# A change to a kernel

A Trainium2 kernel in raw Bass. Each change is traced through the code before it is run; then its result is given, and at the end why.

## The inputs

From the reference program:

~~~python
kernel_name = 'mk_flamingo_gated_d4_seqx_r4_97f1f4'
~~~

The reference program's inputs, by name, type and shape:

~~~text
x: float32 [2, 1024, 256]
ctx_1024: float32 [2, 77, 256]
mask_Bx1x1xS2_fk0: float32 [2, 1, 1, 77]
mask_BxS2_bf1: bool [2, 77]
mask_BxS2_bk0: bool [2, 77]
g_xattn: float32 [4]
g_ffn: float32 [4]
L0_xattn_Wq: float32 [256, 256]
L0_xattn_bq: float32 [256]
L0_xattn_Wk: float32 [256, 256]
L0_xattn_bk: float32 [256]
L0_xattn_Wv: float32 [256, 256]
L0_xattn_bv: float32 [256]
L0_xattn_Wo: float32 [256, 256]
L0_xattn_bo: float32 [256]
L0_ffn_routing_token: float32 [256]
L0_ffn_light_gamma: float32 [256]
L0_ffn_light_w1: float32 [256, 128]
L0_ffn_light_b1: float32 [128]
L0_ffn_light_w2: float32 [128, 256]
L0_ffn_light_b2: float32 [256]
L0_ffn_heavy_gamma: float32 [256]
L0_ffn_heavy_w1: float32 [256, 1024]
L0_ffn_heavy_b1: float32 [1024]
L0_ffn_heavy_w2: float32 [1024, 256]
L0_ffn_heavy_b2: float32 [256]
L1_xattn_g_x: float32 [256]
L1_xattn_b_x: float32 [256]
L1_xattn_g_l: float32 [256]
L1_xattn_b_l: float32 [256]
L1_xattn_Wq: float32 [256, 1024]
L1_xattn_Wkv: float32 [256, 2048]
L1_xattn_Wout: float32 [1024, 256]
L1_xattn_g_o: float32 [256]
L1_xattn_b_o: float32 [256]
L1_ffn_w1: float32 [1024, 256]
L1_ffn_conv_w: float32 [1024, 1, 3]
L1_ffn_conv_b: float32 [1024]
L1_ffn_w2: float32 [256, 1024]
L2_xattn_Wq: float32 [256, 256]
L2_xattn_bq: float32 [256]
L2_xattn_Wk: float32 [256, 256]
L2_xattn_bk: float32 [256]
L2_xattn_Wv: float32 [256, 256]
L2_xattn_bv: float32 [256]
L2_xattn_Wo: float32 [256, 256]
L2_xattn_bo: float32 [256]
L2_ffn_wg: float32 [8, 256]
L2_ffn_bg: float32 [8]
L2_ffn_Wgate: float32 [8, 1024, 256]
L2_ffn_Wup: float32 [8, 1024, 256]
L2_ffn_Wdown: float32 [8, 256, 1024]
L3_xattn_ln_x_g: float32 [256]
L3_xattn_ln_x_b: float32 [256]
L3_xattn_ln_l_g: float32 [256]
L3_xattn_ln_l_b: float32 [256]
L3_xattn_q_gamma: float32 [64]
L3_xattn_k_gamma: float32 [64]
L3_xattn_W_q: float32 [256, 256]
L3_xattn_W_kv: float32 [256, 512]
L3_xattn_W_out: float32 [256, 256]
L3_xattn_b_out: float32 [256]
L3_ffn_ln1_w: float32 [256]
L3_ffn_ln1_b: float32 [256]
L3_ffn_w_qkv: float32 [256, 768]
L3_ffn_w_proj: float32 [256, 256]
L3_ffn_ln2_w: float32 [256]
L3_ffn_ln2_b: float32 [256]
L3_ffn_gate_w: float32 [256, 8]
L3_ffn_gate_b: float32 [8]
L3_ffn_w1: float32 [8, 256, 1024]
L3_ffn_w2: float32 [8, 1024, 256]
~~~

## The kernel

This version passes the check below. Parts that the changes do not touch are left out, as marked.

~~~python
from collections import deque
from contextlib import ExitStack
import concourse.bass as bass
from concourse import mybir
import numpy as np
P = 128
B, S, D = 2, 1024, 256
TOK = B * S
KD = D // P
NT = S // P
TT = TOK // P
CH = 512
NC = TOK // CH
CT = CH // P
# ... lines 15 to 22 left out
EPS = 1e-5
# ... lines 24 to 31 left out
    def add(self, ins):
        self.n += 1
        ins.then_inc(self.sem, 1)
    def wait(self, passed=None):
        if passed is None:
            self.eng.wait_ge(self.sem, self.base + self.n)
        else:
            pause(self.eng, self.sem, self.base + self.n, passed)
# ... lines 40 to 48 left out
class Consts:
    def __init__(self, nc):
        self.nc, self.taken = nc, []
    def semaphore(self, name):
# ... lines 53 to 72 left out
def setup(nc, ctx, io):
    c = Consts(nc)
    def sb(name, shape, dt=F32):
        return ctx.enter_context(nc.sbuf_tensor(name, shape, dt))
# ... lines 77 to 89 left out
    for top in (1, 2):
        io[f"slots_in{top}"] = nc.dram_tensor(f"slots_in{top}", (slot_units(top) * P, ROW), F32, kind="Internal").ap()
    io["rows_out"] = nc.dram_tensor("rows_out", (2 * TOK + slot_units(2) * P, D), F32, kind="Internal").ap()
# ... lines 93 to 122 left out
def norm_stats(nc, dve, step, x, stats, mv, n, parts=P):
# ... lines 124 to 128 left out
def norm_apply(nc, dve, step, out, x, mv, rstd, std, n, parts=P):
# ... lines 130 to 135 left out
def plan_cross(units):
    events = []
    rings, slots = deque((4 + i, None) for i in range(3)), deque((i, None) for i in range(4))
    acts = dves = 0
    def job(kind, *at, pool=rings):
        nonlocal acts
        bank, freed = pool.popleft()
        acts += 1
        events.append(("job", bank, freed, acts, kind, *at))
        pool.append((bank, ("act", acts)))
    def maxima(u, step):
        nonlocal dves
        (a, freed_a), (b, freed_b) = rings.popleft(), rings.popleft()
        events.append(("max", (a, b), (freed_a, freed_b), u, step))
        rings.extend([(a, ("dve", dves + 1)), (b, ("dve", dves + 2))])
        dves += 2
# ... lines 152 to 215 left out
def cross16(nc, c, name, x_in, w, gate, ctx_t, mask=None, to_clear=()):
# ... lines 217 to 224 left out
    with ExitStack() as ctx:
        def sb(n, shape, dt=F32):
            return ctx.enter_context(nc.sbuf_tensor(f"{name}_{n}", shape, dt))
        slots = ctx.enter_context(nc.psum_tensor(f"{name}_slots", [P, 4, 512], F32))
        ring = ctx.enter_context(nc.psum_tensor(f"{name}_ring", [P, 3, 512], F32))
        pv = ctx.enter_context(nc.psum_tensor(f"{name}_pv", [P, CH], F32))
# ... lines 231 to 235 left out
        size, lean, power = sb("size", [P, NC, CT]), sb("lean", [P, NC, CT]), sb("power", [P, CT])
# ... lines 237 to 243 left out
        W = sb("W", [P, 4, 4, P])
# ... lines 245 to 261 left out
        def _(sp):
# ... lines 263 to 268 left out
            if mask is not None:
                sp.dma_start(mask_in[:], mask.rearrange("b n -> (b n)").unsqueeze(0)).then_inc(s["mask_loaded"], 16)
# ... lines 271 to 273 left out
            sp.dma_start(bv[:], w["bv"].unsqueeze(0)).then_inc(s["v_loaded"], 16)
# ... lines 275 to 280 left out
            for rows, spare in to_clear:
                sp.wait_ge(s["out_added"], CT)
                sp.dma_start(rows[:, 0:D].rearrange("(n p) d -> p n d", p=P),
                             c.zeros[:].unsqueeze(1).broadcast_to([P, rows.shape[0] // P, D])).then_inc(c.cleared, 16)
                sp.dma_start(rows[:, D:], spare).then_inc(c.cleared, 16)
        @block.gpsimd
        def _(pool):
# ... lines 288 to 294 left out
            pool.memset(W[:], 0.0).then_inc(s["W_set"], 1)
# ... lines 296 to 312 left out
            def scale(u):
# ... lines 314 to 328 left out
        def _(pe):
# ... lines 330 to 353 left out
            def project(out, u):
                n, q = divmod(u, QUADS)
                pe.wait_ge(s["q_loaded"], 16)
                pe.wait_ge(s["job_done"], done_by("xt", n, KD - 1))
# ... lines 358 to 360 left out
            def maxima(banks, u, step):
                n, q = divmod(u, QUADS)
                b = n // 2
                if step == 0:
                    pe.wait_ge(s["keys_low"], 1)
                    pe.wait_ge(s["low_ready"], u + 1)
                for t in range(4):
                    for e in range(2):
                        j = 2 * step + e
                        rows = slice(32 * j, 32 * j + 32)
                        last = nc.tensor.matmul(bank_of(banks[e])[:, t * P:t * P + SC], Qb[u % QS][rows, t * P:(t + 1) * P], Kb[rows, q, b * SC:b * SC + SC],
                                                start=True, stop=True, tile_position=(32 * j, 0))
                last.then_inc(s["max_psum"], 1)
# ... lines 374 to 442 left out
        def _(act):
            def normalise(n):
                act.wait_ge(s["size_ready"], n + 1)
                if n >= 2:
                    act.wait_ge(s["job_psum"], done_by("xt", n - 2, KD - 1))
# ... lines 448 to 476 left out
            def keep_sums(u):
# ... lines 478 to 480 left out
                nc.scalar.activation(raw[u % 2][:], pv[:], ACT.Copy).then_inc(s["raw_ready"], 1)
# ... lines 482 to 491 left out
        def _(dve):
# ... lines 493 to 508 left out
            def maxima(banks, seen, u, st):
                if seen == 1:
                    dve.wait_ge(s["W_set"], 1)
                dve.wait_ge(s["max_psum"], seen)
                for e in range(2):
                    j = 2 * st + e
                    nc.vector.tensor_reduce(W[:, u % 4, :, 32 * j + 16:32 * j + 17], bank_of(banks[e]).rearrange("p (t n) -> p t n", t=4)[:, :, 0:SC],
                                            AX.X, ALU.max).then_inc(s["bank_done"], 1)
                if st == 1:
                    dve.wait_ge(s["bank_done"], e_done[u])
                    dve.sem_inc(s["mx_ready"], 1)
# ... lines 520 to 525 left out
            def divide(part, u):
# ... lines 527 to 536 left out
                nc.vector.transpose(rsum[:], inv[:].unsqueeze(2).broadcast_to([P, CH // 32, 32])).then_inc(s["rsum_ready"], 1)
# ... lines 538 to 563 left out
def plan_self(units, steps):
    events = []
# ... lines 566 to 569 left out
    def job(kind, *at, pool=rings):
        nonlocal acts
        bank, freed = pool.popleft()
        acts += 1
        events.append(("job", bank, freed, acts, kind, *at))
        pool.append((bank, ("act", acts)))
    def maxima(u, ks):
        nonlocal dves
        for k in ks:
            (a, freed_a), (b, freed_b) = rings.popleft(), rings.popleft()
            events.append(("max", (a, b), (freed_a, freed_b), dves, u, k))
            rings.extend([(a, ("dve", dves + 1)), (b, ("dve", dves + 2))])
            dves += 2
# ... lines 583 to 666 left out
def self16(nc, c, name, w, ln):
# ... lines 668 to 678 left out
    with ExitStack() as ctx:
        def sb(n, shape, dt=F32):
            return ctx.enter_context(nc.sbuf_tensor(f"{name}_{n}", shape, dt))
        slots = ctx.enter_context(nc.psum_tensor(f"{name}_slots", [P, 4, 512], F32))
        ring = ctx.enter_context(nc.psum_tensor(f"{name}_ring", [P, 3, 512], F32))
        pv = ctx.enter_context(nc.psum_tensor(f"{name}_pv", [P, CH], F32))
# ... lines 685 to 690 left out
        power = sb("power", [P, CT])
# ... lines 692 to 698 left out
        W = sb("W", [P, 2, 4, P])
# ... lines 700 to 714 left out
        def _(sp):
            sp.dma_start(lnw[:], ln).then_inc(s["ln_loaded"], 16)
# ... lines 717 to 722 left out
        def _(pool):
            step = Tally(pool, s["pool_step"])
            step.add(pool.memset(power[:], -0.5))
            pool.memset(W[:], 0.0).then_inc(s["rows_set"], 1)
            step.wait()
            def norm(n):
# ... lines 729 to 737 left out
                if n >= 2:
                    pool.wait_ge(s["size_ready"], n + 1)
                    pool.wait_ge(s["job_done"], done_by("xt", n - 2, KD - 1))
# ... lines 741 to 778 left out
            def scale(u):
# ... lines 780 to 794 left out
        def _(pe):
# ... lines 796 to 803 left out
            def project(kind, out, g, lo, wide):
                b, q = divmod(g, QUADS)
                pe.wait_ge(s["q_loaded" if kind == "q" else "k_loaded"], 16)
                pe.wait_ge(s["job_done"], done_by("xt", 2 * b + lo // CH, KD - 1))
# ... lines 808 to 811 left out
            def project_values(out, b, t, n):
                pe.wait_ge(s["v_loaded"], 16)
                pe.wait_ge(s["job_done"], done_by("xt", 2 * b + t // CT, KD - 1))
# ... lines 815 to 819 left out
            def maxima(banks, u, k):
                b, g, h = parts_of(u)
                pe.wait_ge(s["low_ready"], max(low_at["q", g, h], low_at["k", g, k % 2]))
                at, keys = h * CH + k // 4 * P, slice(k % 2 * CH, k % 2 * CH + CH)
                for e in range(2):
                    j = 2 * (k // 2 % 2) + e
                    rows = slice(32 * j, 32 * j + 32)
                    last = nc.tensor.matmul(bank_of(banks[e]), Qb[g % 2][rows, at:at + P], Kb[g % 2][rows, keys], start=True, stop=True, tile_position=(32 * j, 0))
                last.then_inc(s["max_psum"], 1)
# ... lines 829 to 901 left out
        def _(act):
# ... lines 903 to 907 left out
            def evacuate(ps, m, kind, at):
                act.wait_ge(s["job_psum"], m)
                if kind == "xt":
                    n, k = at
                    if n == 0 and k == 0:
                        act.wait_ge(s["ln_loaded"], 16)
# ... lines 914 to 935 left out
            def keep_sums(u):
# ... lines 937 to 939 left out
                nc.scalar.activation(raw[u % 2][:], pv[:], ACT.Copy).then_inc(s["raw_ready"], 1)
# ... lines 941 to 950 left out
        def _(dve):
            step, div = Tally(dve, s["dve_step"]), Tally(dve, s["div_step"])
            def norm(n):
# ... lines 954 to 958 left out
                for t in range(CT):
                    ins = nc.vector.bn_aggr(mv[:, n, t, :], stats[:, t, :])
# ... lines 961 to 964 left out
            def maxima(banks, seen, k):
                dve.wait_ge(s["max_psum"], seen)
                for e in range(2):
                    col = k // 4 * 4 + 2 * (k // 2 % 2) + e
                    nc.vector.tensor_reduce(halves[:, k % 2, col:col + 1], bank_of(banks[e]), AX.X, ALU.max).then_inc(s["bank_done"], 1)
            def turn(out, dves, u):
# ... lines 971 to 975 left out
                nc.vector.tensor_tensor(W[:, u % 2, :, :].rearrange("p t (j d) -> p t j d", d=32)[:, :, :, 16],
# ... lines 977 to 984 left out
            def divide(part, u):
                r = raw[u % 2]
                if part == 0:
# ... lines 988 to 995 left out
                nc.vector.transpose(rsum[:], inv[:].unsqueeze(2).broadcast_to([P, CH // 32, 32])).then_inc(s["rsum_ready"], 1)
# ... lines 997 to 1004 left out
            for e in plan:
                if e[0] == "norm":
                    norm(e[1])
                elif e[0] == "max":
                    seen += 1
                    maxima(e[1], seen, e[5])
                elif e[0] == "turn":
                    turn(bank_of(e[1]), e[3], e[4])
                elif e[0] == "part":
                    divide(*e[1:])
                elif e[0] in ("out", "late"):
                    outs += 1
                    add_out(bank_of(e[1]), e[3], outs, *e[4:])
def plan64(pairs, rms):
# ... lines 1019 to 1025 stand in the diff
        nonlocal slot
        events.append((kind, slot, *at))
        slot += 1
    def maxima(n):
        nonlocal ring, n_max, n_turn
        for at, k, after in waiting[:n]:
            events.append(("max", ring, at, k, n_max))
            ring, n_max = ring + 2, n_max + 1
            if after is not None:
                events.append(("tops", n_turn, at, *after))
# ... lines 1036 to 1041 stand in the diff
        del ready[:n]
    def sums(at, h):
        nonlocal ring
        events.append(("sums", ring, at, h))
        ring += 1
    def steps(at, ts, after):
        ks = [k for t in ts for k in (2 * t, 2 * t + 1)] + [2 * NT + t // 4 for t in ts[::4]]
        return [(at, k, after if k == ks[-1] else None) for k in ks]
# ... lines 1050 to 1076 stand in the diff
        for h in range(2):
            last = (at, 0) if h else (at - 1, 1)
# ... lines 1079 to 1089 stand in the diff
                    sums(*last)
                if rms and h == 0 and g == 2 and more:
                    events.append(("low", None, at + 1))
                if h == 0 and more:
                    for kind in jobs.get((g, 0), ()):
                        job(kind, at + 1)
                        if g == 0 and left > 0:
                            maxima(1)
                            left -= 1
                if g == 0:
# ... lines 1100 to 1111 stand in the diff
                if h == 0 and more:
                    if g == 1 and rms:
                        events.append(("root", None, at + 1))
                    for kind in jobs.get((g, 1), ()):
                        job(kind, at + 1)
# ... lines 1117 to 1129 stand in the diff
                    events.append(("norm", None, 2 + h))
                if g == 2 and 1 <= at <= 2:
                    events.append(("bias", None, 2 * at - 2 + h))
        assert not waiting and not ready
# ... lines 1134 to 1137 left out
    job("wo", *end)
    close(*end)
    return events
def cross64(nc, c, name, w_qkv, w_o, gate, ctx_in, mask, mask_t, ln, rms=None, out_ln=None, out_b=None, x_copy=None):
# ... lines 1142 to 1145 left out
    HALF = S // 2
# ... lines 1147 to 1149 left out
    plan = plan64(PAIRS, rms is not None)
    jobs = [e for e in plan if e[0] in ("cx", "xt", "q", "k", "c", "qs", "ks", "cs", "v")]
# ... lines 1152 to 1158 left out
    with ExitStack() as ctx:
        def sb(n, shape, dt=F32):
            return ctx.enter_context(nc.sbuf_tensor(f"{name}_{n}", shape, dt))
# ... lines 1162 to 1164 left out
        pv = ctx.enter_context(nc.psum_tensor(f"{name}_pv", [P, HALF], F32))
        s2 = [slots[:, 2 * i:2 * i + 2, :].rearrange("p a n -> p (a n)") for i in range(2)]
        acc = sb("acc", [P, TT, D])
# ... lines 1168 to 1171 left out
        power = sb("power", [P, S // 32])
# ... lines 1173 to 1181 left out
        ones_b, ident_b = sb("ones_b", [P, P], BF16), sb("ident_b", [P, P], BF16)
        tops, top = sb("tops", [P, 2 * NT, 3]), sb("top", [P, 2 * NT])
        W = sb("W", [P, 2 * NT, 64], BF16)
# ... lines 1185 to 1189 left out
        mask_in, mask_col = sb("mask_in", [1, B * SC], U8), sb("mask_col", [SC, B], U8)
        mrow, mcol = sb("mrow", [P, B, 4, SC], BF16), sb("mcol", [P, B])
        ob = sb("ob", [P, D])
# ... lines 1193 to 1200 stand in the diff
            raw_in, sq = [[sb(f"{n}{j}", [P, wide]) for j, wide in enumerate((S, S, CW))] for n in ("raw_in", "sq")]
            root = sb("root", [P, (2 * S + CW) // 32])
            root_at = [slice(0, S // 32), slice(S // 32, 2 * S // 32), slice(2 * S // 32, (2 * S + CW) // 32)]
            rest.append((gam, rms))
        n_rest, rows_total = 16 * len(rest), 8 if rms is not None else 7
        names = ("c_loaded ln_loaded rest_loaded mask_loaded rows_set mrow_ready gates_ready w_loaded0 w_loaded1 cx_ready "
                 "cvar_ready csize_ready var_ready size_ready pool_step xn_ready proj_done slot_done0 slot_done1 q_ready k_ready kc_ready qb_ready kb_ready kcb_ready "
                 "max_psum ring_done top_ready turn_step w_ready turn_psum score_psum value_done pool_added raw_ready sums_ready div_step root_turned root_ready root_step "
                 "wo_psum acc_ready close_step ovar_ready olean_ready acc_normed bias_added scaled dve_step")
        s = {n: c.semaphore(f"{name}_{n}") for n in names.split()}
        out_ready = [c.semaphore(f"{name}_out_ready{i}") for i in range(NC)]
# ... lines 1212 to 1224 left out
        def _(sp):
# ... lines 1226 to 1228 left out
            sp.dma_start(lnw[:], ln).then_inc(s["ln_loaded"], 16)
            load_w(0)
            sp.dma_start(mask_in[:], mask.rearrange("b n -> (b n)").unsqueeze(0)).then_inc(s["mask_loaded"], 16)
            sp.dma_start(mask_col[:], mask_t).then_inc(s["mask_loaded"], 16)
            for dst, src in rest:
                sp.dma_start(dst[:], src).then_inc(s["rest_loaded"], 16)
# ... lines 1235 to 1238 left out
            if x_copy is not None:
                for n in range(NC):
                    sp.wait_ge(out_ready[n], 1)
                    sp.dma_start(tiles_of(x_copy, n * CH, CT), x[:, n * CT:(n + 1) * CT, :]).then_inc(c.base_stored, 16)
        @block.gpsimd
        def _(pool):
# ... lines 1245 to 1247 left out
            pool.memset(ones_b[:], 1.0).then_inc(s["rows_set"], 1)
            pool.memset(W[:], 0.0).then_inc(s["rows_set"], 1)
            pool.tensor_copy(ident_b[:], c.ident[:]).then_inc(s["rows_set"], 1)
            if rms is not None:
                pool.memset(sq[2][:], 0.0).then_inc(s["rows_set"], 1)
# ... lines 1253 to 1261 stand in the diff
                return pool.tensor_scalar(to, to, -1.0, None, ALU.mult)
            def norm(n):
                pool.wait_ge(s["var_ready"], n + 1)
                step.add(pool.tensor_scalar(size[:, n, :], mv[:, n, :, 1], 1.0 + EPS, EPS * EPS, ALU.mult, ALU.add))
                step.wait()
                step.add(pool.tensor_tensor(size[:, n, :], size[:, n, :], power[:, 0:CT], ALU.pow))
                step.wait()
                lean_out(lean[:, n, :], mv[:, n, :, 0], size[:, n, :]).then_inc(s["size_ready"], 1)
            def set_gates():
                pool.wait_ge(s["rest_loaded"], n_rest)
                pool.tensor_scalar(ob[:], ob[:], c.gates[:, gate:gate + 1], None, ALU.mult).then_inc(s["gates_ready"], 1)
                if out_ln is not None:
                    pool.tensor_scalar(og[:], og[:], c.gates[:, gate:gate + 1], None, ALU.mult).then_inc(s["gates_ready"], 1)
            def add_bias(n):
                pool.wait_ge(s["gates_ready"], 2 if out_ln is not None else 1)
                pool.wait_ge(s["xn_ready"], n + 1)
                chunk = x[:, n * CT:(n + 1) * CT, :]
# ... lines 1279 to 1293 stand in the diff
                pool.tensor_tensor(chunk, chunk, part, ALU.add).then_inc(out_ready[n], 1)
            for e in plan:
                if e[0] == "bias":
                    add_bias(e[2])
# ... lines 1298 to 1303 stand in the diff
                    pool.tensor_tensor(csize[:], csize[:], power[0:SC, 0:B], ALU.pow).then_inc(s["csize_ready"], 1)
                elif e[0] == "norm":
# ... lines 1306 to 1321 left out
                        ins = nc.gpsimd.tensor_tensor(added[h][:], added[h][:], probs[:, n % PROBS, :, :], ALU.add)
                    ins.then_inc(s["pool_added"], 1)
# ... lines 1324 to 1329 stand in the diff
                for k in range(KD):
                    for b in range(B):
# ... lines 1332 to 1340 left out
            def project(kind, m, at):
                out = slot_free(pe, m)
                b, wi = at // PAIRS, w[at % 2]
                if kind == "q":
                    pe.wait_ge(s[f"w_loaded{at % 2}"], 16 * (at // 2) + 16)
                    if at % PAIRS == 0:
                        for h in range(2):
                            slot_used(pe, slot_of["xt", 2 * b + h])
# ... lines 1349 to 1412 left out
            def score(m, at, h, kt):
                i = at % 2
                if h == 0 and kt == 0:
                    if rms is None:
# ... lines 1417 to 1431 left out
                for e in range(2):
                    d = slice(64 * e, 64 * e + 64)
                    last = nc.tensor.matmul(out[:, e * HALF:(e + 1) * HALF], ones_b[d, :], shift[i][d, h * HALF:(h + 1) * HALF],
                                            start=False, stop=True, tile_position=(64 * e, 0))
                last.then_inc(s["score_psum"], 1)
            def value(at, h, kt):
# ... lines 1438 to 1446 left out
                for e in range(2):
                    last = nc.tensor.matmul(pv[64 * e:64 * e + 64, :], V[i][:, kt, 64 * e:64 * e + 64], probs[:, n % PROBS, e, :],
# ... lines 1449 to 1464 left out
            for e in plan:
# ... lines 1466 to 1471 left out
                elif e[0] == "turn":
                    m, n, at, lo, hi = e[1:]
# ... lines 1474 to 1479 stand in the diff
                    turn_context(e[1])
                elif e[0] == "xt":
# ... lines 1482 to 1487 left out
        def _(act):
            act.wait_ge(s["rows_set"], rows_total)
            def normalise(n):
                if n >= 2:
                    act.wait_ge(s["proj_done"], projected["xt", n - 2])
                act.wait_ge(s["size_ready"], n + 1)
                for t in range(CT):
# ... lines 1495 to 1501 stand in the diff
                        ins = nc.scalar.activation(cT[:, k, b * SC:(b + 1) * SC], s2[m % 2][:, k * CH + b * P:k * CH + b * P + SC], ACT.Identity,
# ... lines 1503 to 1508 stand in the diff
                                               bias=lnw[:, k, 1:2], scale=lnw[:, k, 0:1])
                ins.then_inc(slot_done[m % 2], 1)
            def evacuate(kind, m, at):
                ps, i = s2[m % 2], at % 2
                act.wait_ge(s["proj_done"], projected[kind, at])
                if rms is not None and kind in ("q", "k", "c"):
# ... lines 1515 to 1517 left out
                    ins = nc.scalar.activation(sq[j][:, cols], ps[:, cols], ACT.Square, scale=0.125)
                    if kind == "c":
                        ins = nc.scalar.activation(V[i][0:SC, NT, :], ps[0:SC, CH:CH + P], ACT.Copy)
                elif kind == "q":
                    nc.scalar.activation(Qb[i][:], ps, ACT.Copy, scale=0.125).then_inc(s["qb_ready"], 1)
                    ins = nc.scalar.activation(Q[i][:], ps, ACT.Copy, scale=0.125)
# ... lines 1524 to 1544 left out
                act.wait_ge(s["kc_ready"], at + 1)
                nc.scalar.activation(Kb[i][:, S:n_keys], K[i][:, S:n_keys], ACT.Copy).then_inc(s["kcb_ready"], 1)
            def close(n):
# ... lines 1548 to 1555 stand in the diff
                if n >= PROBS:
                    act.wait_ge(s["value_done"], n - PROBS + 1)
                    act.wait_ge(s["pool_added"], added_after(n - PROBS))
                p = probs[:, n % PROBS, :, :].rearrange("p e n -> p (e n)")
                if kt == NT:
# ... lines 1561 to 1563 left out
                    ins = nc.scalar.activation(p, s2[m % 2], ACT.Exp, bias=mcol[:, b:b + 1])
# ... lines 1565 to 1567 left out
            for e in plan:
# ... lines 1569 to 1579 left out
                elif e[0] == "xt":
# ... lines 1581 to 1590 left out
        def _(dve):
            step, turn_step, div = Tally(dve, s["dve_step"]), Tally(dve, s["turn_step"]), Tally(dve, s["div_step"])
            root_step, closing = Tally(dve, s["root_step"]), Tally(dve, s["close_step"])
            step.add(nc.vector.memset(mcol[:], -1e30))
            step.add(nc.vector.memset(mrow[:], 0.0))
            def context_norm():
# ... lines 1597 to 1600 left out
                for b in range(B):
                    ins = nc.vector.bn_aggr(cmv[:, b, :], cstats[:, b, :])
# ... lines 1603 to 1608 left out
            def masks():
                dve.wait_ge(s["mask_loaded"], 32)
                step.wait()
                for e in range(2):
                    ins = nc.vector.tensor_scalar(mrow[64 * e:64 * e + 1], mask_in[:].rearrange("p (b n) -> p b n", b=B).unsqueeze(2).broadcast_to([1, B, 4, SC]),
# ... lines 1614 to 1658 left out
            def turn(n, at, lo, hi, used):
                tiles = [a.rearrange("p (e t) k -> p e t k", e=2)[:, :, lo:hi, :] for a in (tops[:], W[:])]
# ... lines 1661 to 1669 left out
            def keep_raw(at, h):
# ... lines 1671 to 1674 left out
                nc.vector.tensor_copy(raw[h][:], pv[:]).then_inc(s["raw_ready"], 1)
            def divide(u, at, h):
# ... lines 1677 to 1685 left out
                div.add(nc.vector.transpose(bank, inv[:].unsqueeze(2).broadcast_to([P, HALF // 32, 32])))
# ... lines 1687 to 1691 left out
            def add_out(m, at, h):
                b, pair = divmod(at, PAIRS)
                dve.wait_ge(s["wo_psum"], 2 * at + h + 1)
                a = acc[:, b * NT + h * HT:b * NT + (h + 1) * HT, :].rearrange("p t d -> p (t d)")
# ... lines 1696 to 1700 left out
            def close(n, m):
                chunk, part = x[:, n * CT:(n + 1) * CT, :], acc[:, n * CT:(n + 1) * CT, :]
                slot_used(dve, m)
                if out_ln is None:
                    dve.wait_ge(s["bias_added"], n + 1)
# ... lines 1706 to 1725 stand in the diff
                if e[0] == "cnorm":
                    context_norm()
                elif e[0] == "norm":
# ... lines 1729 to 1788 left out
def ffn0(nc, c, name, gate, io):
# ... lines 1790 to 1799 left out
    with ExitStack() as ctx:
        def sb(n, shape, dt=F32):
            return ctx.enter_context(nc.sbuf_tensor(f"{name}_{n}", shape, dt))
# ... lines 1803 to 1806 left out
        tok, gam = sb("tok", [P, D]), sb("gam", [P, KD, 2])
# ... lines 1808 to 1815 left out
        top, lift, least, part = sb("top", [P, B]), sb("lift", [P, B]), sb("least", [P, B, NT]), sb("part", [P, B])
# ... lines 1817 to 1832 left out
        def _(sp):
            sp.dma_start(gam[:], io["l0_gammas"]).then_inc(s["gam_loaded"], 16)
# ... lines 1835 to 1843 left out
        def _(pool):
# ... lines 1845 to 1863 left out
            def scale_weights():
                pool.wait_ge(s["gam_loaded"], 16)
                pool.wait_ge(s["w1_loaded"], 32)
                for k in range(KD):
                    pool.tensor_scalar(w1l[:, k, :], w1l[:, k, :], gam[:, k, 0:1], None, ALU.mult).then_inc(s["w1_scaled"], 1)
                    pool.tensor_scalar(w1h[:, k, :], w1h[:, k, :], gam[:, k, 1:2], None, ALU.mult).then_inc(s["w1_scaled"], 1)
            def set_rest():
# ... lines 1871 to 1882 left out
                for n in range(NC):
                    chunk = x[:, n * CT:(n + 1) * CT, :]
                    pool.wait_ge(s["xn_ready"], n + 1)
                    pool.tensor_tensor(chunk, chunk, b2l[:].unsqueeze(1).broadcast_to([P, CT, D]), ALU.add).then_inc(s["biased"], 1)
            def light(n):
                chunk = x[:, n * CT:(n + 1) * CT, :]
                pool.wait_ge(s["biased"], n + 1)
                pool.wait_ge(s["light_kept"], n + 1)
                pool.tensor_tensor(chunk, chunk, yl[n % 2][:], ALU.add).then_inc(s["light_added"], 1)
            def heavy(n):
                chunk = yh[:, n * CT:(n + 1) * CT, :]
                pool.wait_ge(s["heavy_kept"], n + 1)
                pool.tensor_tensor(chunk, chunk, b2h[:].unsqueeze(1).broadcast_to([P, CT, D]), ALU.add).then_inc(s["heavy_added"], 1)
            for e in plan:
# ... lines 1897 to 1906 left out
                elif e[0] == "centre" and e[1]:
                    pool.wait_ge(s["total_ready"], e[1])
                    pool.tensor_tensor(half[:], total[:], up[:, 0:B], ALU.pow).then_inc(s["half_ready"], 1)
        @block.tensor
        def _(pe):
# ... lines 1912 to 1957 left out
            def add_up(n):
                pe.wait_ge(s["part_ready"], n + 1)
                nc.tensor.matmul(sums[:, 0:B], c.ones[:], part[:], start=True, stop=True).then_inc(s["sum_ready"], 1)
# ... lines 1961 to 1987 left out
        def _(act):
# ... lines 1989 to 1998 left out
            def gelu(n, i):
# ... lines 2000 to 2003 left out
                nc.scalar.activation(dst, hid[:, (n * H + i) % 2, :], ACT.Gelu, bias=b1[:, i:i + 1]).then_inc(s["act_done"], 1)
            def light(n):
# ... lines 2006 to 2008 left out
                nc.scalar.activation(yl[n % 2][:].rearrange("p t d -> p (t d)"), out[:].rearrange("p t d -> p (t d)"), ACT.Copy,
                                     scale=gate_col).then_inc(s["light_kept"], 1)
            def heavy(n):
                act.wait_ge(s["heavy_psum"], n + 1)
                nc.scalar.activation(yh[:, n * CT:(n + 1) * CT, :].rearrange("p t d -> p (t d)"), out[:].rearrange("p t d -> p (t d)"), ACT.Copy,
                                     scale=gate_col).then_inc(s["heavy_kept"], 1)
# ... lines 2015 to 2043 left out
        def _(dve):
# ... lines 2045 to 2097 left out
            def add_round(j, i, n):
# ... lines 2099 to 2106 left out
                nc.vector.scalar_tensor_tensor(least[:], now.broadcast_to([P, B, NT]), ONE_K, ex[:, :, 0:NT], ALU.mult, ALU.min).then_inc(s["least_ready"], 1)
                dve.wait_ge(s["least_ready"], n + 1)
                nc.vector.tensor_reduce(part[:], least[:], AX.X, ALU.add).then_inc(s["part_ready"], 1)
# ... lines 2110 to 2146 left out
            def close(n):
# ... lines 2148 to 2154 left out
                ins.then_inc(s["out_ready"], 1)
# ... lines 2156 to 2198 left out
def ffn1(nc, c, name, gate, io):
# ... lines 2200 to 2207 left out
    with ExitStack() as ctx:
        def sb(n, shape, dt=F32):
            return ctx.enter_context(nc.sbuf_tensor(f"{name}_{n}", shape, dt))
        x, xn, xq = c.x, sb("xn", [P, 2, CT, D]), sb("xq", [P, KD, TOK], BF16)
        stats, mv, power = sb("stats", [P, CT, 6]), sb("mv", [P, NC, CT, 2]), sb("power", [P, CT])
        size, lean = sb("size", [P, NC, CT]), sb("lean", [P, NC, CT])
        top, scale, step_size = sb("top", [P, CT]), sb("scale", [P, CT]), sb("step_size", [P, TT])
        w = [sb("w1", [P, KD * DH]), sb("w2", [P, MH * D])]
        wt = [sb("w1t", [P, KD, DH], BF16), sb("w2t", [P, MH, D], BF16)]
        part, mean, unit = sb("part", [P, 2]), sb("mean", [P, 2]), sb("unit", [P, 2])
# ... lines 2218 to 2225 left out
        def ps(n, shape):
            return ctx.enter_context(nc.psum_tensor(f"{name}_{n}", shape, F32))
# ... lines 2228 to 2272 left out
        def _(pe):
            def total(i):
# ... lines 2275 to 2277 left out
                nc.tensor.matmul(rows[:, i, 0:1], c.ones[:], part[:, i:i + 1], start=True, stop=True).then_inc(s["total_psum"], 1)
# ... lines 2279 to 2381 left out
        def _(act):
# ... lines 2383 to 2396 left out
            def keep_steps(n):
                act.wait_ge(s["mean_ready"], 1)
                act.wait_ge(s["step_psum"], n + 1)
                nc.scalar.activation(row[:, n * CH:(n + 1) * CH], rows[:, n % 2, :], ACT.Copy, scale=mean[:, 0:1]).then_inc(s["row_ready"], 1)
            def keep_weights(i):
# ... lines 2402 to 2404 left out
                nc.scalar.activation(wt[i][:].rearrange("p k m -> p (k m)"), w[i][:], ACT.Identity, bias=whole_part[:, 0:1]).then_inc(s["w2_ready" if i else "w1_ready"], 1)
            def silu(g, half):
# ... lines 2407 to 2413 left out
                nc.scalar.activation(act_out[g % KEEP][:, half * CH:(half + 1) * CH], mixed[:, half, :], ACT.Silu, bias=conv[:, g % MH, 3:4]).then_inc(s["silu_done"], 1)
# ... lines 2415 to 2420 left out
            def floor(b, m):
                a, n = act_out[(b * MH + m) % KEEP], b * MH + m
                act.wait_ge(s["shifted"], n + 1)
                nc.scalar.activation(a[:], a[:], ACT.Relu, bias=whole_part[:, 1:2]).then_inc(s["floored"], 1)
                act.wait_ge(s["floored"], n + 1)
                nc.scalar.activation(hq[:, b, m, :], a[:], ACT.Identity, bias=whole_part[:, 2:3]).then_inc(s["hq_ready"], 1)
# ... lines 2427 to 2442 left out
        def _(dve):
# ... lines 2444 to 2454 left out
            def quantise(n):
                chunk, cols = xn[:, n % 2, :, :], slice(n * CT, (n + 1) * CT)
# ... lines 2457 to 2470 left out
                nc.vector.tensor_scalar(chunk, chunk, ROUND - 128.0, ROUND + 127.0, ALU.max, ALU.min).then_inc(s["quant_ready"], 1)
            def add_weights(i):
                dve.wait_ge(s["w2_loaded" if i else "w1_loaded"], 16)
                nc.vector.tensor_reduce(part[:, i:i + 1], w[i][:], AX.X, ALU.add, apply_absolute_value=True).then_inc(s["part_ready"], 1)
# ... lines 2475 to 2562 left out
def moe(nc, c, name, x_out, gate, top, io, w, ln=None, base=None):
# ... lines 2564 to 2579 left out
    with ExitStack() as ctx:
        def sb(n, shape, dt=F32):
            return ctx.enter_context(nc.sbuf_tensor(f"{name}_{n}", shape, dt))
        def ps(n, shape):
            return ctx.enter_context(nc.psum_tensor(f"{name}_{n}", shape, F32))
        x, xn, xT = c.x, sb("xn", [P, TT, ROW]), sb("xT", [P, KD, TOK])
        stats, mv, power = sb("stats", [P, CT, 6]), sb("mv", [P, NC, CT, 2]), sb("power", [P, CT])
# ... lines 2587 to 2600 left out
        at, at_row = sb("at", [P, top, TT]), sb("at_row", [P, top, TT], U32)
# ... lines 2602 to 2639 left out
        def _(sp):
# ... lines 2641 to 2656 left out
            if direct:
                for n in range(NC):
                    sp.wait_ge(s["out_ready"], n + 1)
# ... lines 2660 to 2675 left out
        def _(pool):
# ... lines 2677 to 2701 left out
            pool.tensor_copy(xn[:, :, D:], row_no[:].unsqueeze(2).broadcast_to([P, TT, ROW - D])).then_inc(s["ids_set"], 1)
# ... lines 2703 to 2755 left out
        def _(pe):
# ... lines 2757 to 2777 left out
            def keep_busy(n):
                for _ in range(n):
                    nc.tensor.matmul(out_ps[1][:].rearrange("p a n -> p (a n)"), zero_w[:], zero_x[:], start=True, stop=True)
# ... lines 2781 to 2902 left out
        def _(dve):
# ... lines 2904 to 2920 left out
            def add_bias(n):
# ... lines 2922 to 2924 left out
                nc.vector.tensor_tensor(lg[:, n * CT:(n + 1) * CT, :], lg_ps[n][:, 0:CT * E].rearrange("p (t e) -> p t e", e=E),
                                        br[:].unsqueeze(1).broadcast_to([P, CT, E]), ALU.add).then_inc(s["lg_ready"], 1)
            def choose(h):
                part = slice(h * NT, (h + 1) * NT)
# ... lines 2929 to 3079 left out
def pack16(wq, bq, wk, bk, wv, bv, wo, bo):
# ... lines 3081 to 3085 left out
    bias = [padded((zero if v is None else v).reshape(1, D)).reshape(16, 32) for v in (bq, bk)]
# ... lines 3087 to 3102 left out
def numbers():
    part = np.arange(P, dtype=np.float32).reshape(P, 1)
# ... lines 3105 to 3109 left out
        at = np.array([first + n - 1 for first, n in slot_tiles(top)], np.float32)
# ... lines 3111 to 3114 left out
def kernel(**inputs):
# ... lines 3116 to 3122 left out
    for n, v in arrays.items():
        v = np.ascontiguousarray(v)
        feed[f"in_{n}"] = v
        io[n] = nc.dram_tensor(f"in_{n}", v.shape, mybir.dt.from_np(v.dtype), kind="ExternalInput").ap()
    io["out"] = nc.dram_tensor("out_0", (TOK + slot_units(1) * P, D), F32, kind="ExternalOutput").ap()
    io["x6"] = nc.dram_tensor("x_6", (TOK, D), F32, kind="Internal").ap()
# ... lines 3129 to 3133 left out
def program(nc, io):
    with ExitStack() as ctx:
        c = setup(nc, ctx, io)
        io["scratch"] = nc.dram_tensor("scratch", (TT, P), F32, kind="Internal").ap()
# ... lines 3138 to 3150 left out
        cross64(nc, c, "l3x", io["l3_qkv"], io["l3_wo"], 3, io["ctx"], io["mask3"], io["mask3_t"], io["l3_ln"],
                    rms=io["l3_gam"], out_b=io["l3_bo"], x_copy=io["x6"])
# ... lines 3153 to 3205 left out
~~~

## The check

Each version is built for the chip and then run in the instruction-level simulator with its race detector on. The run must end, and the outputs must be finite and agree with the reference within bounds. A version can fail by a data race, a semaphore race, a deadlock, NaN or inf, wrong values, a read of memory that it has not written, or a refusal by the build. The simulator fills memory that was never written with NaN and refuses most reads of bytes that still belong to an earlier tile.

## Change 1, to the kernel above

~~~diff
--- before.py
+++ after.py
@@ -1019,7 +1019,8 @@
     phases = B * pairs
     jobs = {(0, 0): ["q", "k"], (0, 1): ["c", "qs", "ks", "cs"]} if rms else {(0, 0): ["q"], (0, 1): ["c"], (1, 0): ["k"]}
     jobs[2, 1] = ["v"]
-    caps = ((4, 2, 4, 4, 2), (3, 2, 3, 4, 0) if rms else (2, 2, 3, 2, 0))
+    caps = ((0, 0, 0, 2, 2), (4, 3, 3, 4, 0)) if rms else ((0, 0, 4, 4, 2), (2, 2, 3, 2, 0))
+    first_caps = ((6, 3, 0, 2, 2), (4, 3, 3, 4, 0)) if rms else ((4, 3, 4, 4, 2), (2, 3, 3, 3, 0))
     events, slot, ring, n_max, n_turn = [], 0, 0, 0, 0
     waiting, ready = [], []
     def job(kind, *at):
@@ -1036,6 +1037,8 @@
                 ready.append((n_turn, at, *after))
                 n_turn += 1
         del waiting[:n]
+    def busy(n):
+        events.append(("busy", None, n))
     def turn(n):
         for at in ready[:n]:
             job("turn", *at)
@@ -1050,27 +1053,33 @@
     def close(at, h):
         if at % pairs == pairs - 1:
             events.append(("close", None, at // pairs * 2 + h))
-    events += [("cnorm", None), ("norm", None, 0)]
+    events += [("norm", None, 0), ("norm", None, 1), ("cnorm", None)]
+    busy(14)
+    job("xt", 0)
+    busy(4)
+    job("xt", 1)
     job("cx")
-    events.append(("norm", None, 1))
-    job("xt", 0)
-    job("xt", 1)
+    busy(6)
     for kind in ("q", "k", "c") + (("qs", "ks", "cs") if rms else ()):
         job(kind, 0)
     if rms:
         events.append(("root", None, 0))
         job("v", 0)
         events.append(("low", None, 0))
+        busy(16)
     waiting += steps(0, range(0, 4), (0, 4)) + steps(0, range(4, NT), (4, NT))
     if rms:
-        maxima(12)
+        for t in range(NT + 1):
+            busy(3 if t else 0)
+            maxima(1)
     else:
         for t in range(NT):
             maxima(1)
             if t < NT - 1:
                 events.append(("early", slot, 0, t))
         job("v", 0)
-        maxima(4)
+        busy(2)
+        maxima(1)
     turn(1)
     for at in range(phases):
         more = at + 1 < phases
@@ -1079,11 +1088,12 @@
             for g in range(5):
                 if h == 0 and g == 2 and more:
                     waiting += steps(at + 1, range(NT), (0, NT))
-                left, due = caps[h][g], len(ready)
+                left, due = (caps if at else first_caps)[h][g], len(ready)
+                late = rms and h == 0 and g in (2, 3)
                 for kt in range(2 * g, min(2 * g + 2, NT + 1)):
                     events.append(("score", slot, at, h, kt))
                     slot += 1
-                    if not (rms and h == 0 and g == 2):
+                    if not late:
                         maxima(min(left, 1))
                         left -= 1
                 if g == 1 and last[0] >= 0:
@@ -1100,12 +1110,12 @@
                     if last[0] >= 0:
                         events.append(("value", None, *last, NT))
                     if h and left > 0:
-                        maxima(1)
-                        left -= 1
+                        maxima(min(left, 2))
+                        left -= 2
                 else:
                     for kt in (2 * g - 2, 2 * g - 1):
                         events.append(("value", None, at, h, kt))
-                    if left > 0:
+                    if left > 0 and not late:
                         maxima(1)
                         left -= 1
                 turn(due)
@@ -1117,13 +1127,15 @@
                         if left > 0:
                             maxima(1)
                             left -= 1
+                if g == 3 and last[0] < 0 and late:
+                    maxima(left)
                 if g == 3 and last[0] >= 0:
                     job("wo", *last)
                     if last != (phases - 1, 0):
                         close(*last)
                     if left > 0:
-                        maxima(1)
-                        left -= 1
+                        maxima(min(left, 2) if late else 1)
+                        left -= 2 if late else 1
                 if at == 0 and g == 4:
                     job("xt", 2 + h)
                 if at == 0 and g == 2:
@@ -1193,8 +1205,8 @@
         rest = [(wo, w_o), (ob, row_tile(out_b if out_ln is None else out_ln[1], P))]
         if out_ln is not None:
             og = sb("og", [P, D])
-            ostats, omv = sb("ostats", [P, CT, 6]), sb("omv", [P, CT, 2])
-            osize, olean = sb("osize", [P, CT]), sb("olean", [P, CT])
+            ostats, omv = sb("ostats", [P, CT, 6]), sb("omv", [P, 2, CT, 2])
+            osize, olean = sb("osize", [P, 2, CT]), sb("olean", [P, 2, CT])
             rest.append((og, row_tile(out_ln[0], P)))
         if rms is not None:
             gam = sb("gam", [P, 2])
@@ -1253,9 +1265,6 @@
             step = Tally(pool, s["pool_step"])
             step.add(pool.memset(power[:], -0.5))
             step.wait()
-            if rms is not None:
-                pool.wait_ge(s["rest_loaded"], n_rest)
-                step.add(pool.tensor_scalar(gam[:, 0:1], gam[:, 0:1], 0.125, None, ALU.mult))
             def lean_out(to, mean, scale):
                 step.add(pool.tensor_tensor(to, mean, scale, ALU.mult))
                 step.wait()
@@ -1279,15 +1288,16 @@
                 pool.tensor_tensor(chunk, chunk, ob[:].unsqueeze(1).broadcast_to([P, CT, D]), ALU.add).then_inc(s["bias_added"], 1)
             def close(n):
                 chunk, part = x[:, n * CT:(n + 1) * CT, :], acc[:, n * CT:(n + 1) * CT, :]
+                i = n % 2
                 pool.wait_ge(s["ovar_ready"], n + 1)
-                step.add(pool.tensor_scalar(osize[:], omv[:, :, 1], EPS, None, ALU.add))
-                step.wait()
-                step.add(pool.tensor_tensor(osize[:], osize[:], power[:, 0:CT], ALU.pow))
-                step.wait()
-                lean_out(olean[:], omv[:, :, 0], osize[:]).then_inc(s["olean_ready"], 1)
-                if n == NC - 1:
+                step.add(pool.tensor_scalar(osize[:, i, :], omv[:, i, :, 1], EPS, None, ALU.add))
+                step.wait()
+                step.add(pool.tensor_tensor(osize[:, i, :], osize[:, i, :], power[:, 0:CT], ALU.pow))
+                step.wait()
+                lean_out(olean[:, i, :], omv[:, i, :, 0], osize[:, i, :]).then_inc(s["olean_ready"], 1)
+                if n >= NC - 2:
                     return
-                pool.wait_ge(s["acc_normed"], n + 1)
+                pool.wait_ge(s["acc_normed"], CT * (n + 1))
                 pool.tensor_tensor(part, part, og[:].unsqueeze(1).broadcast_to([P, CT, D]), ALU.mult).then_inc(s["scaled"], 1)
                 pool.wait_ge(s["scaled"], n + 1)
                 pool.wait_ge(s["bias_added"], n + 1)
@@ -1298,6 +1308,9 @@
                 elif e[0] == "close" and out_ln is not None:
                     close(e[2])
                 elif e[0] == "cnorm":
+                    if rms is not None:
+                        pool.wait_ge(s["rest_loaded"], n_rest)
+                        step.add(pool.tensor_scalar(gam[:, 0:1], gam[:, 0:1], 0.125, None, ALU.mult))
                     pool.wait_ge(s["cvar_ready"], 1)
                     step.add(pool.tensor_scalar(csize[:], cmv[:, :, 1], EPS, None, ALU.add))
                     step.wait()
@@ -1324,6 +1337,9 @@
         @block.tensor
         def _(pe):
             pe.wait_ge(s["rows_set"], rows_total)
+            def keep_busy(n):
+                for _ in range(n):
+                    nc.tensor.matmul(pv[:], ones_b[:], W[:, 0:8, :].rearrange("p t k -> p (t k)"), start=True, stop=True)
             def turn_context(m):
                 out = slot_free(pe, m)
                 pe.wait_ge(s["cx_ready"], 1)
@@ -1474,6 +1490,8 @@
                     turn(m, n, lo, hi)
                 elif e[0] == "sums":
                     sums(*e[1:])
+                elif e[0] == "busy":
+                    keep_busy(e[2])
                 elif e[0] == "wo":
                     project_out(*e[1:])
                 elif e[0] == "cx":
@@ -1495,7 +1513,6 @@
                     ins = nc.scalar.activation(xn[:, n % 2, t, :], x[:, n * CT + t, :], ACT.Identity, scale=size[:, n, t:t + 1], bias=lean[:, n, t:t + 1])
                 ins.then_inc(s["xn_ready"], 1)
             def keep_context(m):
-                act.wait_ge(s["ln_loaded"], 16)
                 act.wait_ge(s["proj_done"], projected["cx",])
                 for k in range(KD):
                     for b in range(B):
@@ -1503,6 +1520,8 @@
                                                    bias=lnw[:, k, 3:4], scale=lnw[:, k, 2:3])
                 ins.then_inc(slot_done[m % 2], 1)
             def keep_x(m, n):
+                if n == 0:
+                    act.wait_ge(s["ln_loaded"], 16)
                 act.wait_ge(s["proj_done"], projected["xt", n])
                 for k in range(KD):
                     ins = nc.scalar.activation(lT[:, k, n * CH:(n + 1) * CH], s2[m % 2][:, k * CH:(k + 1) * CH], ACT.Identity,
@@ -1548,8 +1567,7 @@
                 act.wait_ge(s["olean_ready"], n + 1)
                 for t in range(CT):
                     part = acc[:, n * CT + t, :]
-                    ins = nc.scalar.activation(part, part, ACT.Identity, scale=osize[:, t:t + 1], bias=olean[:, t:t + 1])
-                ins.then_inc(s["acc_normed"], 1)
+                    nc.scalar.activation(part, part, ACT.Identity, scale=osize[:, n % 2, t:t + 1], bias=olean[:, n % 2, t:t + 1]).then_inc(s["acc_normed"], 1)
             def exponentials(m, at, h, kt):
                 n = item(at, h, kt)
                 act.wait_ge(s["score_psum"], n + 1)
@@ -1706,20 +1724,28 @@
                     nc.vector.scalar_tensor_tensor(chunk, part, c.gates[:, gate:gate + 1], chunk, ALU.mult, ALU.add).then_inc(out_ready[n], 1)
                     return
                 if n:
-                    dve.wait_ge(s["acc_normed"], n)
+                    dve.wait_ge(s["ovar_ready"], n)
+                if n >= 2:
+                    dve.wait_ge(s["acc_normed"], CT * (n - 1))
                 for t in range(CT):
                     closing.add(nc.vector.bn_stats(ostats[:, t, :], part[:, t, :]))
                 closing.wait()
                 for t in range(CT):
-                    ins = nc.vector.bn_aggr(omv[:, t, :], ostats[:, t, :])
+                    ins = nc.vector.bn_aggr(omv[:, n % 2, t, :], ostats[:, t, :])
                 ins.then_inc(s["ovar_ready"], 1)
                 if n == NC - 1:
-                    dve.wait_ge(s["gates_ready"], 2)
-                    dve.wait_ge(s["acc_normed"], n + 1)
-                    nc.vector.tensor_tensor(part, part, og[:].unsqueeze(1).broadcast_to([P, CT, D]), ALU.mult).then_inc(s["scaled"], 1)
-                    dve.wait_ge(s["scaled"], n + 1)
-                    dve.wait_ge(s["bias_added"], n + 1)
-                    nc.vector.tensor_tensor(chunk, chunk, part, ALU.add).then_inc(out_ready[n], 1)
+                    finish(n - 1)
+                    finish(n)
+            def finish(n):
+                dve.wait_ge(s["gates_ready"], 2)
+                dve.wait_ge(s["bias_added"], n + 1)
+                for t in range(n * CT, (n + 1) * CT):
+                    dve.wait_ge(s["acc_normed"], t + 1)
+                    closing.add(nc.vector.tensor_tensor(acc[:, t, :], acc[:, t, :], og[:], ALU.mult))
+                closing.wait()
+                for t in range(n * CT, (n + 1) * CT):
+                    ins = nc.vector.tensor_tensor(x[:, t, :], x[:, t, :], acc[:, t, :], ALU.add)
+                ins.then_inc(out_ready[n], 1)
             dve.wait_ge(s["rows_set"], rows_total)
             m_wo, used = None, 0
             for e in plan:
~~~

### Trace

1. Inventory, in order.
- Plan: new `caps`/`first_caps`, a "busy" event, prologue norm 0, norm 1, cnorm, xt 0, xt 1, cx (job slots 0, 1, 2), and `late` for rms.
- `omv`, `osize`, `olean` gain an axis of 2.
- Pool: the `gam` scaling moves into "cnorm"; `close` indexes by `n % 2` and returns for n >= 2.
- PE: `keep_busy` reads `ones_b` and W[:, 0:8, :] and writes `pv`.
- ACT: the `ln_loaded` wait moves to `keep_x`; `acc_normed` counts tiles.
- DVE: new waits in `close`, and `finish` for chunks 2 and 3.

2. Do the caps drain `waiting`? `steps` for t 0..3 gives 8+1 = 9 entries, and 9 more for t 4..7. The rms prologue runs `maxima(1)` NT+1 = 9 times, leaving 9. Phase 0, h=0, g=0, left 6: two by scores, two by q and k, two of the (0,1) jobs: 6. g=1, left 3: two by scores, one by values. Zero remain. g=2 adds 18, and left is 0. g=3: `last[0] < 0 and late` gives `maxima(2)`. g=4: 1+1. h=1: g=0 2+2, g=1 3, g=2 3, g=3 2+1+1. Total 4+14 = 18. Empty.

3. Non-rms, phase 0: 9 remain after 8+1. g=0: two scores, q, c = 4. g=1: 3, leaving 2. g=2: 20 wait, and 2+1+v = 4 leaves 16. g=3: three run (no wo yet), leaving 13. g=4: 2, leaving 11. h=1: 2, 3, 3, 3 leaves 0. Later phases: 4+4+2 = 10, then 2, 2, 3 makes 17, and g=3 takes the eighteenth. Both lists end empty before g=4, where `due` = 1 turns the last group. The assertion holds.

4. Can `maxima(min(left, 1))` go negative? With cap 0 and two scores, the second call is `maxima(-1)`, whose slice `waiting[:-1]` would take nearly everything. The two-score zero caps in `caps` are at h=0, g=0 and g=1 (both kinds), where the list was just found empty, so the slice is empty. The rms zero at g=2 is under `late`, which skips the calls. h=1, g=4 has one score only, hence `maxima(0)`. In non-rms phases `left` otherwise reaches zero only after the second score. Harmless here, though fragile.

5. Does a busy matmul race with W? W is [P, 16, 64] bf16; the slice is 8*64 = 512 columns, matching `pv` [P, 512] fp32, one bank. K and M are 128, both operands bf16 in SBUF: legal. First write: `pool.memset(W[:], 0.0)` and the `ones_b` memset, both counted in `rows_set`, and PE waits for `rows_total`. The next writer is DVE on "tops", emitted only after the ninth maxima. In rms the last busy(3) stands before that ninth maxima; in non-rms busy(2) does too. DVE waits for `max_psum` of the ninth, and the Trainium skill's TensorE page says matmuls complete in program order, so the reads are over. No busy follows a "tops".

6. Does busy disturb `pv`? Every busy precedes every "value" in the plan, and PE is in order. DVE reads `pv` in `keep_raw` only after values. The bank is separate from `slots` and `ring`, so no open group there loses its bits and no row-tiled maxima shares the bank. The results are ones times zeros, finite. Other engines' event chains are partly left out; the printed branches match by name.

7. Slots after reordering. xt 0 takes slot 0, xt 1 slot 1, cx slot 2, q slot 3, k slot 4, c slot 5. Who orders c's read of `cT`? Before, cx was slot 0 and xt 1 slot 2, so the wait on xt 1 covered cx. Now q's waits on xt 0 and xt 1 do not. But `slot_free` for k at slot 4 must wait until slot 2, the same pair of banks, is evacuated by `keep_context`, whose last activation increments `slot_done[0]`. c comes after k on PE, so `cT` is complete. Any extra wait in the omitted lines of `project` is not needed.

8. `lnw`: the first ACT reader is now `keep_x` with n == 0, which carries the wait; `keep_context` follows on the same queue. Closed. The ACT order normalise 0, 1, keep_x 0, 1, keep_context matches PE's order, with no circular wait: `normalise` waits on `proj_done` only from n = 2.

9. `gam`: the loading DMAs are waited for by `rest_loaded >= n_rest`, then the scaling is added to `step`, csize's add follows, and `step.wait()` covers both before `csize_ready`. Norms 0 and 1 no longer imply it, so a reader needs cnorm. DVE takes cnorm before any q or k work; its apply lines are left out, but `csize` is made on Pool and must be awaited through `csize_ready`. SP issues `rest` with no printed wait on Pool, so no cycle is seen.

10. Close with `out_ln`, NC = 4, CT = 4. DVE n=1 waits `ovar_ready >= 1`, so bn_aggr of n=0 has finished with `ostats`; it writes omv[1]. n=2 waits `ovar_ready >= 2` and `acc_normed >= 4`: ACT did chunk 0 after `olean_ready >= 1`, so Pool has read omv[0] and ACT has read osize[0], olean[0]. Pool rewrites those only after `ovar_ready >= 3`, which follows DVE's wait. n=3 waits for 8, the same for index 1. Closed on both indices.

11. Who finishes each chunk? Pool does 0 and 1, waiting for `acc_normed` 4 and 8, and `scaled` 1 and 2. For 2 and 3 Pool returns, and DVE runs finish(2), finish(3) after `ovar_ready` reaches 4. Tiles t = 8..15 wait for 9..16, which ACT reaches using `olean_ready` 3 and 4; Pool needs only `ovar_ready` for those, so no deadlock. `closing.wait()` stands between the multiply and the add, and a semaphore is one of the cures the Vector page names for a same-engine read after write. `bias_added` orders x, and `gates_ready >= 2` orders `og`. `finish` is bound before the plan loop calls it. Values equal the old formula.

12. Ring and queue order: `late` places two maxima after wo. Four banks over three make PE wait for DVE, which reaches the "max" event after wo and close. Those need `wo_psum` and `bias_added`, both from earlier plan events (bias 1 at phase 1 h=1, close 1 at phase 2). No cycle. The next phase's maxima follow its q, k and "low" events.

13. Weighing. The riskiest new access is the busy read of W, closed by the ninth maxima's `max_psum` standing between it and "tops". Second is `cT` in c, closed by `slot_free` of k. The residual risk lies in omitted consumers of `gam` and omitted event branches. The forecast is a pass.

Verdict before the run: it passes the check (chance of passing: 84 in 100).

### Result

The version passed the check. It also gave the right result on a Trainium2 chip.

## Why change 1 passed

A near version failed with a data race:

~~~text
RaceCondition: Single-core race (core 0)
READ(l1x_lnw) without proper synchronization with prior op WRITE(l1x_lnw) that updates l1x_ln_loaded to 16, but this READ only waited on l1x_ln_loaded >= 0 since its last clear or decrement (42 increments before that are not counted). The prior op is SDMA packets on HWDGE queue of SP (qSPDynamicHW) engines 0,1,2,3,4,5,6,7,8,9,10,11,12,13,14,15 (#28 on engine 0).
Prior Instruction I-3003 :  SP DMACopy out=[dt.float32@l1x_lnw_set:[[8, 128], [1, 8]]] in=[dt.float32@in_l1_ln_set:[[8, 128], [1, 8]]] queue=qSPDynamicHW mode=Copy oob_is_err=True cce_op=AluOpType.bypass single_packet=False ant_dge_precooked=True  update:S[l1x_ln_loaded]+=16
[cut]
~~~

From that version to this one:

~~~diff
--- before.py
+++ after.py
@@ -1071,6 +1071,6 @@
     if rms:
         for t in range(NT + 1):
+            busy(3 if t else 0)
             maxima(1)
-            busy(3)
     else:
         for t in range(NT):
@@ -1079,6 +1079,6 @@
                 events.append(("early", slot, 0, t))
         job("v", 0)
+        busy(2)
         maxima(1)
-        busy(4)
     turn(1)
     for at in range(phases):
@@ -1514,5 +1514,4 @@
                 ins.then_inc(s["xn_ready"], 1)
             def keep_context(m):
-                act.wait_ge(s["ln_loaded"], 16)
                 act.wait_ge(s["proj_done"], projected["cx",])
                 for k in range(KD):
@@ -1522,4 +1521,6 @@
                 ins.then_inc(slot_done[m % 2], 1)
             def keep_x(m, n):
+                if n == 0:
+                    act.wait_ge(s["ln_loaded"], 16)
                 act.wait_ge(s["proj_done"], projected["xt", n])
                 for k in range(KD):
~~~

The change moves `job("cx")` behind `job("xt", 0)` and `job("xt", 1)`. In the earlier kernel `keep_context` ran first on ACT, and its `act.wait_ge(s["ln_loaded"], 16)` also protected the later `keep_x` reads. Now `keep_x` for chunk 0 is the first printed ACT reader of `lnw`, through `bias=lnw[:, k, 1:2], scale=lnw[:, k, 0:1]`. Its `if n == 0:` wait orders that read after the SP load, and the in-order ACT queue carries the wait forward to `keep_x` for chunk 1 and to `keep_context`.

The near version left the wait in `keep_context`. Its run reports a READ of `l1x_lnw` that waited on `l1x_ln_loaded >= 0`, against the write I-3003 that adds 16. The cut message names no reader; the `keep_x` activation for `xt` 0 is the first printed read of `lnw` with no such wait before it. The two versions also differ in where `busy` stands around `maxima(1)`, but those matmuls do not touch `lnw` and carry no wait on its load. The wait on `proj_done` does not help there: the transposes of `xn` need no `lnw` data, so nothing printed ties them to that load.

The rule comes from the message and from the DMA skill page: a DMA's data may be read once its full increment, here 16, has been waited for. SP's early issue of the load is not completion. The chip result was right for the version with the moved wait; the near version on a chip is not run.

The trace in hindsight. Step 8 found the new first reader of `lnw` and the wait that moved with it, which is the near version's reported fault. The recounts of steps 2 and 3 hold: 9 maxima remain after the prologue and are drained in phase 0, and the 18 that each phase but the last adds are drained within that phase, for both kinds. The numbers of steps 10 and 11 (`acc_normed` 4, 8, then 9 to 16) also hold. Step 5 rested on the left-out DVE wait for "tops", step 7 on the unprinted body of `slot_free`, step 9 on unprinted readers of `gam`, and step 12 on the unprinted ring size. The pass settles these for the simulator: no race was reported on W, `cT` or `gam`. One correct chip result agrees but proves no order.

To carry over. When a change reorders jobs on an engine, find the new first reader of each DMA-loaded buffer and check that this read is still ordered after a wait for the load's full count.
